# A change to a kernel

A Trainium2 kernel in raw Bass. Each change is traced through the code before it is run; then its result is given, and at the end why.

## The inputs

The reference program's inputs, by name, type and shape:

~~~text
x: float32 [8, 512, 256]
ctx_1024: float32 [8, 512, 256]
L0_xattn_Wq: float32 [256, 256]
L0_xattn_bq: float32 [256]
L0_xattn_Wk: float32 [256, 256]
L0_xattn_bk: float32 [256]
L0_xattn_Wv: float32 [256, 256]
L0_xattn_bv: float32 [256]
L0_xattn_Wo: float32 [256, 256]
L0_xattn_bo: float32 [256]
L0_ffn_W1: float32 [8, 1024, 256]
L0_ffn_b1: float32 [8, 1024]
L0_ffn_W2: float32 [8, 256, 1024]
L0_ffn_b2: float32 [8, 256]
~~~

## The kernel

This version passes the check below. Parts that the changes do not touch are left out, as marked.

~~~python
from contextlib import ExitStack
import concourse.bass as bass
from concourse import mybir
F32 = mybir.dt.float32
F32R = mybir.dt.float32r
ALU = mybir.AluOpType
ACT = mybir.ActivationFunctionType
AX = mybir.AxisListType
P = 128
B = 8
S = 512
D = 256
H = 16
HD = D // H
INTER = 1024
C = S // P
F = D // P
OC = INTER // P
QUADS = H // 4
UNITS = QUADS * 16
LEAD = 28
# ... lines 22 to 25 left out
HALF = 64
KN, KS = HALF - 1, HALF
PAIRS = H // 2
NATS = 3
# ... lines 30 to 46 stand in the diff
LAST_YT_BANKS = (4, 5)
LAST_Z_BANKS = (0, 3, 7, 2)
def xattn_ffn(nc, x, ctxT, wqT, bq, wkT, bk, wvT, bv, woT, bo, w1, b1, w2T, b2, out):
    with ExitStack() as stack:
        def sb(name, shape, dt=F32):
            return stack.enter_context(nc.sbuf_tensor(name, shape, dt))
        def pb(name):
            return stack.enter_context(nc.psum_tensor(name, [P, S], F32))
        def sem(name):
            return stack.enter_context(nc.semaphore(name))
        ident = sb("ident", [P, P])
# ... lines 58 to 62 left out
        w_hi = sb("w_hi", [P, 4, F, D], F32R)
        w_lo = sb("w_lo", [P, 4, F, D], F32R)
# ... lines 65 to 69 left out
        ctx_hi = sb("ctx_hi", [P, F, S], F32R)
        ctx_lo = sb("ctx_lo", [P, F, S], F32R)
        ctx_in = sb("ctx_in", [P, F, S])
        normed = sb("normed", [P, C, D])
        normedT_hi = sb("normedT_hi", [P, F, S], F32R)
        normedT_lo = sb("normedT_lo", [P, F, S], F32R)
# ... lines 76 to 78 left out
        rstd = [sb(f"rstd{i}", [P, C]) for i in range(2)]
        shift = [sb(f"shift{i}", [P, C]) for i in range(2)]
        hi = sb("hi", [P, 2, 2, S], F32R)
        lo = sb("lo", [P, 2, 2, S], F32R)
        qs = sb("qs", [P, PAIRS, S], F32R)
# ... lines 84 to 90 stand in the diff
        even_sum = sb("even_sum", [P, S])
        pair_ctx = sb("pair_ctx", [P, S])
        odd_sum = sb("odd_sum", [P, S])
        sums = sb("sums", [P, 32])
        inv_small = sb("inv_small", [P, 32])
        inv_sum = sb("inv_sum", [P, S])
        attnT_hi = sb("attnT_hi", [P, 2, S], F32R)
        attnT_lo = sb("attnT_lo", [P, 2, S], F32R)
        y = sb("y", [P, C, D])
        w1_in = sb("w1_in", [P, OC, D])
        w2_in = sb("w2_in", [P, OC, D])
        b1_in = sb("b1_in", [P, OC])
# ... lines 103 to 109 stand in the diff
        w_in = probs[0][:, :, :].rearrange("p w (f d) -> p w f d", f=F)
        st_bank = [pb("st0"), pb("st1")]
        nat_bank = [pb(f"nat{i}") for i in range(NATS)]
        pv_bank = pb("pv")
        misc = [pb("misc0"), pb("misc1")]
# ... lines 115 to 119 left out
        ffn_loaded = sem("ffn_loaded")
# ... lines 121 to 130 left out
        act_set = sem("act_set")
        st_done = sem("st_done")
        nat_done = sem("nat_done")
        pv_done = sem("pv_done")
# ... lines 135 to 140 stand in the diff
        yT_done = sem("yT_done")
        z_done = sem("z_done")
        w21_done = sem("w21_done")
        exp_done = sem("exp_done")
        xT_ready = sem("xT_ready")
        yT_ready = sem("yT_ready")
# ... lines 147 to 151 left out
        w21_hi_ready = sem("w21_hi_ready")
        w_hi_ready = sem("w_hi_ready")
        w_ready = sem("w_ready")
        even_out = sem("even_out")
# ... lines 156 to 166 stand in the diff
        y_ready = sem("y_ready")
        out_ready = sem("out_ready")
# ... lines 169 to 172 left out
        norm_ready = [sem("xnorm_ready"), sem("ynorm_ready")]
        v_stacked = sem("v_stacked")
        attn_ready = sem("attn_ready")
        ctx_ready = sem("ctx_ready")
# ... lines 177 to 188 left out
        last_wo = sem("last_wo")
        last_y = sem("last_y")
# ... lines 191 to 199 stand in the diff
            if not post and FIRST_LEAD + 2 * u < u + LEAD:
                return [(b, FIRST_LEAD + 2 * u + i) for i in range(2)]
            n = u + LEAD
# ... lines 203 to 208 stand in the diff
            if not (isinstance(value, int) and value <= 0):
                eng.wait_ge(s, value)
        def wait_apart(eng, s, value):
            wait(eng, s, value)
            if not isinstance(value, int):
                eng.sem_inc(passed[eng.engine], 1)
# ... lines 215 to 223 left out
        def _(sp):
            def load_x(b):
                sp.dma_start(x_in[:, :, :], x[b].rearrange("(p c) d -> p c d", c=C)).then_inc(x_loaded, 16)
# ... lines 227 to 236 left out
            def stack_quad(b, g):
                wait_apart(sp, st_done, UNITS * (b - 1) + 16 * g + 16)
                rows = slice(64 * (g % 2), 64 * (g % 2) + 64)
                for which, dst in ((1, ks), (0, qs)):
                    wait_apart(sp, lo_ready, 4 * b + QK_ORDER.index((which, g // 2)) + 1)
                    for s, halves in enumerate(SLOTS):
                        src = (hi, lo)[halves[which]]
# ... lines 244 to 250 stand in the diff
                             max_hi[:, :].bitcast(F32)).then_inc(max_rows, 16)
            def store_out(b, half):
                wait_apart(sp, out_ready, 2 * b + half + 1)
                sp.dma_start(out[b].rearrange("(p c) d -> p c d", c=C)[:, 2 * half:2 * half + 2, :],
                             y[:, 2 * half:2 * half + 2, :]).then_inc(stored, 16)
            def gather_sums(b, pair):
                n = 2 * b + pair
                wait_apart(sp, even_out, n + 1)
                wait_apart(sp, odd_copied, n + 1)
                wait_apart(sp, recip_ready, n)
                sp.dma_start(sums[0:64, :], even_sum[16:P:32, :]).then_inc(sums_in, 16)
                sp.dma_start(sums[64:P, :], odd_sum[0:P:32, :]).then_inc(sums_in, 16)
# ... lines 263 to 269 left out
            def spread_inverse(b, pair):
                n = 2 * b + pair
                wait_apart(sp, inv_saved, 32 * n + 32)
                wait_apart(sp, attn_ready, n)
                sp.dma_start(inv_sum[:, :],
                             inv_dram.rearrange("j t s -> (j t) s").unsqueeze(1).to_broadcast([8, HD, S]))\
# ... lines 276 to 284 stand in the diff
                    wait_apart(sp, w21_done, 2 * b)
                    wait_apart(sp, b2_part_ready, b)
                    load_ffn(b)
# ... lines 288 to 312 stand in the diff
            load_x(0)
            load_ctx(0)
            load_w(WK, wkT, const_qk)
            sp.dma_start(bqk[:, 1, :], bk).then_inc(const_qk, 16)
            load_w(WQ, wqT, const_qk)
# ... lines 318 to 341 left out
        def _(pe):
            mm = nc.tensor.matmul
            def stay_warm(n, bank):
                for _ in range(n):
                    mm(misc[bank][:, 0:P], ones[:, :], ident[:, :], start=True, stop=True)
            def nat(b, n):
                g, c, (jj, jp) = n // 16, n % 16 // 4, NAT_HEADS[n % 4]
# ... lines 349 to 357 stand in the diff
                if u % 16 == 0:
                    wait(pe, max_rows, 16 * (4 * b + g + 1))
                wait(pe, exp_done, UNITS * b + u - (2 if not prep and u >= LAST_ST + 2 else 1))
                mm(st_of(u, prep)[:, :], ks[rows, 2 * g + jj, kc * P:(kc + 1) * P], qs[rows, 2 * g + jj, :],
                   start=True, stop=True).then_inc(st_done, 1)
            def pv(b, n):
# ... lines 364 to 372 left out
                for j in range(4):
                    last = mm(pv_bank[32 * j:32 * j + 32, :], vs[:, kc, 4 * g + j, :],
                              probs[n % 2][:, j, :], start=(kc == 0), stop=(kc == 3),
                              tile_position=(0, 32 * j), skip_group_check=True)
                last.then_inc(pv_done, 1)
            def product(dst, left, right, start=True, stop=True):
                for n, (i, j) in enumerate(((0, 0), (1, 0), (0, 1))):
                    last = mm(dst, left[i], right[j], start=start and n == 0, stop=stop and n == 2)
                return last
# ... lines 382 to 402 stand in the diff
                last = product(misc[bank][:, :], halves((w_hi, w_lo), ALL, w, f, slice(m * P, (m + 1) * P)),
# ... lines 404 to 412 stand in the diff
                                   halves((w_hi, w_lo), ALL, WV, f, ALL), start=(f == 0), stop=(f == F - 1))
                if c % 2:
                    last.then_inc(v_done, 1)
# ... lines 416 to 535 stand in the diff
                            pv(b - 1, 15)
                    jobs(b, u, post, prep)
# ... lines 538 to 540 left out
            pe.wait_ge(ctx_ready, 1)
# ... lines 542 to 550 left out
            for i in (2, 3):
                for f in range(F):
                    qk(0, i, FIRST_BANKS[i], f)
            pe.wait_ge(w_ready, 3)
            for c in range(C):
                v(0, c, 6 + c // 2)
            pe.wait_ge(lo_ready, 4)
# ... lines 558 to 568 stand in the diff
            pv(LAST, 15)
            pe.wait_ge(last_comb, 1)
            pe.wait_ge(exp_done, UNITS * B)
            for c in range(C):
                last = mm(misc[LAST_SUMS_BANK][:, 8 * c:8 * c + 8], odd_sum[:, c * P:(c + 1) * P],
# ... lines 574 to 588 stand in the diff
            for c in range(C):
                wo_part(misc[LAST_WO_BANKS[c]][:, 0:D], c, 1).then_inc(last_wo, 1)
            pe.wait_ge(b2_part_ready, B)
            pe.wait_ge(w21_ready, B)
# ... lines 593 to 608 left out
        def _(act):
# ... lines 610 to 615 left out
            def xT_copy(b, f, bank):
                wait(act, xT_done, 2 * b + f + 1)
                wait(act, z_done, 2 * (b - 2))
                wait(act, qk_done, 4 * b)
                act.activation(normedT_hi[:, f, :], misc[bank][:, :], ACT.Copy).then_inc(xT_hi, 1)
            def yT_copy(b, f, bank, prep):
                wait(act, yT_done, 2 * b + f + 1)
                wait(act, qk_done, 4 * (b + 2) if prep else 0)
                wait(act, z_done, 2 * b)
                act.activation(normedT_hi[:, f, :], misc[bank][:, :], ACT.Copy).then_inc(yT_hi, 1)
# ... lines 626 to 643 left out
            def odd_quad(b, pair):
                n = 2 * b + pair
                wait(act, pv_done, 16 * b + 8 * pair + 8)
                wait(act, sums_in, 32 * n)
                act.activation(odd_sum[:, :], pv_bank[:, :], ACT.Copy).then_inc(odd_copied, 1)
            def normalise(which, b, src, c0, c1):
                wait(act, rstd_ready[which], b + 1)
                for c in range(c0, c1):
                    act.activation(normed[:, c, :], src[:, c, :], ACT.Identity, bias=shift[which][:, c:c + 1],
                                   scale=rstd[which][:, c:c + 1]).then_inc(norm_ready[which], 1)
            def b2_copy(b):
# ... lines 655 to 670 stand in the diff
                wait(act, qk_done, 4 * b)
                act.activation(ctx_hi[:, :, :], ctx_in[:, :, :], ACT.Copy).then_inc(ctx_hi_ready, 1)
            def attn_split(b, pair):
                n = 2 * b + pair
                wait(act, divided, n + 1)
                wait(act, wo_done, 2 * b)
                act.activation(attnT_hi[:, pair, :], pair_ctx[:, :], ACT.Copy).then_inc(attn_hi_ready, 1)
            def turn(b, post, prep, load):
# ... lines 679 to 685 stand in the diff
                    if prep:
                        if u == 6:
                            wait(act, xT_done, 2 * (b + 1))
# ... lines 689 to 727 stand in the diff
            act.wait_ge(dve_set, 1)
            act.wait_ge(const_qk, CONSTS_QK)
            act.activation(w_hi[:, WK], w_in[:, WK], ACT.Copy).then_inc(w_hi_ready, 1)
            ctx_split(0)
            act.activation(w_hi[:, WQ], w_in[:, WQ], ACT.Copy, scale=SCALE).then_inc(w_hi_ready, 1)
            act.activation(bqk[:, 0, :], bq_in[:, :], ACT.Copy, scale=SCALE).then_inc(act_set, 1)
# ... lines 734 to 737 left out
            xT_copy(0, 1, 3)
            hi_half(0, 1, FIRST_BANKS[1])
            act.wait_ge(const_in, CONSTS)
            act.activation(w_hi[:, WV], w_in[:, WV], ACT.Copy).then_inc(w_hi_ready, 1)
# ... lines 742 to 748 stand in the diff
            ctx_split(1)
            turns(act, turn)
            w21_copy(LAST)
            attn_split(LAST, 1)
            act.wait_ge(yT_done, 2 * LAST)
# ... lines 754 to 757 left out
        def _(dve):
            def row_max(b, n):
                g = n // 16
                wait(dve, nat_done, UNITS * b + n + 1)
# ... lines 762 to 774 stand in the diff
                    dve.bn_stats(stats[which][:, c, :], src[:, c, :]).then_inc(stat_done[which], 1)
            def aggregate(which, b):
                wait(dve, stat_done[which], 4 * b + 4)
                wait_apart(dve, norm_ready[which], 4 * b)
                for c in range(C):
                    dve.bn_aggr(mean_var[which][:, c, :], stats[which][:, c, :]).then_inc(aggr_done[which], 1)
            def lo_half(b, i, bank):
                which, m = QK_ORDER[i]
# ... lines 783 to 786 left out
            def rest(dst, src, hi_part, done):
                dve.tensor_tensor(dst, src, hi_part.bitcast(F32), ALU.subtract).then_inc(done, 1)
            def xT_rest(b, f, bank):
                wait(dve, xT_hi, 2 * b + f + 1)
                wait(dve, qk_done, 4 * b)
                wait(dve, z_done, 2 * (b - 2))
                rest(normedT_lo[:, f, :], misc[bank][:, :], normedT_hi[:, f, :], xT_ready)
            def yT_rest(b, f, bank, prep):
                wait(dve, yT_hi, 2 * b + f + 1)
                wait(dve, qk_done, 4 * (b + 2) if prep else 0)
                wait(dve, z_done, 2 * b)
                rest(normedT_lo[:, f, :], misc[bank][:, :], normedT_hi[:, f, :], yT_ready)
# ... lines 799 to 806 stand in the diff
                                         w_hi[:, w].bitcast(F32), ALU.mult, ALU.subtract).then_inc(w_ready, 1)
            def v_copy(b, half, bank):
                wait(dve, v_done, 2 * b + half + 1)
                wait(dve, v_stacked, 4 * b)
                dve.tensor_tensor(v_nat[:, 2 * half:2 * half + 2, :],
                                  misc[bank][:, :].rearrange("p (c d) -> p c d", c=2), bv_all[:, :, :].to_broadcast([P, 2, D]),
                                  ALU.add).then_inc(v_ready, 1)
            def odd_quad(b, pair):
                n = 2 * b + pair
                wait(dve, odd_copied, n + 1)
                wait(dve, even_masked, n + 1)
                wait(dve, attn_ready, n)
                dve.scalar_tensor_tensor(pair_ctx[:, :], pv_bank[:, :], half_hi[:, 0:1], even_ctx[:, :],
                                         ALU.mult, ALU.add).then_inc(odd_out, 1)
# ... lines 821 to 825 left out
            def y_half(b, half, bank):
# ... lines 827 to 833 left out
            def out_half(b, half, bank):
                wait(dve, z_done, 2 * b + half + 1)
                wait(dve, yb_ready, b + 1)
                dve.tensor_tensor(y[:, 2 * half:2 * half + 2, :],
                                  misc[bank][:, :].rearrange("p (c d) -> p c d", c=2),
# ... lines 839 to 844 stand in the diff
                    if u >= 56 and load:
                        u0, row = 56, b + 2
                    if u0 is not None:
                        if u == u0:
                            wait(dve, x_loaded, 16 * (row + 1))
                        if u in (u0, u0 + 1):
                            c = 2 * (u - u0)
# ... lines 852 to 896 stand in the diff
            dve.tensor_reduce(half_lo[:, :], halves[:, 0], AX.XY, ALU.add).then_inc(dve_set, 1)
            dve.tensor_reduce(half_hi[:, :], halves[:, 1], AX.XY, ALU.add).then_inc(dve_set, 1)
# ... lines 899 to 912 left out
            w_rest(WV)
            lo_half(0, 2, FIRST_BANKS[2])
            w_rest(WO)
            lo_half(0, 3, FIRST_BANKS[3])
# ... lines 917 to 925 stand in the diff
            dve.scalar_tensor_tensor(odd_sum[:, :], pv_bank[:, :], half_lo[:, 0:1], odd_sum[:, :],
                                     ALU.mult, ALU.add).then_inc(last_comb, 1)
            dve.wait_ge(even_masked, 2 * B)
            dve.wait_ge(attn_ready, 2 * LAST + 1)
# ... lines 930 to 967 left out
        def _(pool):
# ... lines 969 to 989 left out
            def divide(b, pair):
                n = 2 * b + pair
                wait(pool, inv_ready, 16 * n + 16)
                wait(pool, odd_out, n + 1)
                pool.tensor_tensor(pair_ctx[:, :], pair_ctx[:, :], inv_sum[:, :], ALU.mult).then_inc(divided, 1)
# ... lines 995 to 1034 left out
            def turn(b, post, prep, load):
                if not post:
                    inverse_root(0, b + 1)
# ... lines 1038 to 1055 stand in the diff
                if load:
                    inverse_root(0, b + 2)
                add_bo(b)
            pool.memset(ident[:, :], 0.0).then_inc(pool_set, 1)
# ... lines 1060 to 1109 left out
~~~

## The check

Each version is built for the chip and then run in the instruction-level simulator with its race detector on. The run must end, and the outputs must be finite and agree with the reference within bounds. A version can fail by a data race, a semaphore race, a deadlock, NaN or inf, wrong values, a read of memory that it has not written, or a refusal by the build. The simulator fills memory that was never written with NaN and refuses most reads of bytes that still belong to an earlier tile.

## Change 1, to the kernel above

~~~diff
--- before.py
+++ after.py
@@ -30,17 +30,26 @@
 LAST = B - 1
 B2_STEPS = 11
 WQ, WK, WV, WO = range(4)
-ATTN_SPLIT = 59
+ATTN_SPLIT = 58
 ST_HEADS = ((0, 0), (0, 1), (1, 0), (1, 1))
 NAT_HEADS = ((0, 1), (0, 0), (1, 1), (1, 0))
 STACKS = 2 * len(SLOTS) * 16
 QK_ORDER = ((1, 0), (1, 1), (0, 0), (0, 1))
-QK_UNITS = (8, 9, 15, 16, 17, 19, 20, 21)
 QK_BANKS = (0, 1, 0, 1)
 FIRST_BANKS = (0, 1, 4, 5)
-W21_UNITS = ((29, 31, 32, 33, 34, 35, 36, 37), (51, 53, 55, 57, 59, 60, 61, 63))
+RING = UNITS + QUADS
+STEPS = ((0, 0), (0, 1), (1, 0), (1, 1))
+K_UNITS = (4, 5, 7, 8)
+XT_UNITS = (12, 13)
+Q_UNITS = (16, 17, 19, 20)
+B2_UNIT = 22
+WO_UNITS = (24, 25, 27, 28)
+V_UNITS = (32, 33, 35, 36)
+YT_UNITS = (39, 40)
 Z_UNITS = (44, 45, 47, 48)
-HALF_UNITS = (10, 17, 20, 22)
+W21_UNITS = ({51: (0, 1), 52: (2, 3), 53: (4, 5), 55: (6, 7)},
+             {56: (0,), 57: (1, 2), 59: (3, 4), 60: (5,), 61: (6,), 63: (7,)})
+HALF_UNITS = (9, 10, 21, 22)
 LAST_ST = 42
 LAST_WO_BANKS = (4, 5, 6, 1)
 LAST_SUMS_BANK, LAST_INV_BANK = 2, 3
@@ -84,7 +93,7 @@
         ks = sb("ks", [P, PAIRS, S], F32R)
         v_nat = sb("v_nat", [P, C, D])
         vs = sb("vs", [P, C, H, 32])
-        neg_max = sb("neg_max", [P, 2, 16])
+        neg_max = sb("neg_max", [P, 2, P])
         max_hi = sb("max_hi", [16, P], F32R)
         probs = [sb(f"probs{i}", [P, 4, S]) for i in range(2)]
         even_ctx = sb("even_ctx", [P, S])
@@ -103,7 +112,6 @@
         b2_in = sb("b2_in", [1, D])
         b2_part = sb("b2_part", [P, 5, D])
         b2_all = sb("b2_all", [P, D])
-        w21_half = sb("w21_half", [P, D])
         w21_hi = sb("w21_hi", [P, F, D], F32R)
         w21_lo = sb("w21_lo", [P, F, D], F32R)
         inv_dram = nc.dram_tensor("inv_dram", (4, 2, S), F32, kind="Internal").ap()
@@ -135,6 +143,7 @@
         maxT_done = sem("maxT_done")
         xT_done = sem("xT_done")
         qk_done = sem("qk_done")
+        half_done = {job: sem(f"{job}_half_done") for job in ("k", "xT", "q", "wo", "v", "yT", "z", "w21")}
         v_done = sem("v_done")
         wo_done = sem("wo_done")
         b2_done = sem("b2_done")
@@ -156,11 +165,9 @@
         even_masked = sem("even_masked")
         odd_copied = sem("odd_copied")
         b2_ready = sem("b2_ready")
-        w21_first = sem("w21_first")
         w21_ready = sem("w21_ready")
         max_done = sem("max_done")
         lo_ready = sem("lo_ready")
-        max_ready = sem("max_ready")
         v_ready = sem("v_ready")
         odd_out = sem("odd_out")
         recip_ready = sem("recip_ready")
@@ -191,9 +198,13 @@
         last_norm = sem("last_norm")
         last_z = sem("last_z")
         passed = {e.engine: sem(f"passed_{n}") for e, n in
-                  ((nc.sync, "sp"), (nc.vector, "dve"), (nc.gpsimd, "pool"))}
-        def nat_of(n):
-            return nat_bank[n % NATS if n < UNITS - 1 else 1]
+                  ((nc.sync, "sp"), (nc.vector, "dve"), (nc.gpsimd, "pool"), (nc.tensor, "pe"))}
+        def at_nat(n):
+            return n + n // 16
+        def at_maxT(g):
+            return 17 * g + 16
+        def ring(at):
+            return nat_bank[at % NATS]
         def st_of(u, prep):
             return (st_bank + nat_bank)[u % 3] if not prep and u >= LAST_ST else st_bank[u % 2]
         def nats_of(b, u, post, prep):
@@ -203,6 +214,11 @@
             if n < UNITS:
                 return [(b, n)]
             return [(b + 1, n - UNITS)] if prep else []
+        def maxT_of(b, u, prep):
+            n = u + LEAD
+            if n % 16 or (n > UNITS and not prep):
+                return None
+            return (b, n // 16 - 1) if n <= UNITS else (b + 1, (n - UNITS) // 16 - 1)
         CONSTS_QK = 4 * 16
         CONSTS = 4 * 16
         def wait(eng, s, value):
@@ -244,7 +260,7 @@
                         sp.dma_start(dst[s:P:4, 2 * g:2 * g + 2, :].bitcast(F32),
                                      src[rows, which, g // 2, :].bitcast(F32)).then_inc(stacked[g], 16)
             def store_max(b, g):
-                wait_apart(sp, max_ready, 4 * b + g + 1)
+                wait_apart(sp, max_done, RING * b + at_maxT(g) + 1)
                 wait_apart(sp, st_done, UNITS * (b - 1) + 16 * g + 16)
                 dst = qs[KN:P:HALF, 2 * g:2 * g + 2, :].bitcast(F32)
                 sp.dma_start(dst.rearrange("a h (c t) -> a (h c) t", c=C),
@@ -276,9 +292,12 @@
                     .then_inc(inv_ready, 16)
             def turn(b, post, prep, load):
                 if post:
+                    stack_quad(b, 3)
                     gather_sums(b - 1, 1)
-                    stack_quad(b, 3)
                 store_max(b, 1)
+                if load:
+                    wait_apart(sp, norm_ready[0], 4 * (b + 2))
+                    load_x(b + 2)
                 if post:
                     save_inverse(b - 1, 1)
                     spread_inverse(b - 1, 1)
@@ -288,25 +307,23 @@
                 if prep:
                     stack_quad(b + 1, 0)
                 store_max(b, 2)
+                if prep:
+                    stack_quad(b + 1, 1)
+                gather_sums(b, 0)
                 if load:
-                    wait_apart(sp, norm_ready[0], 4 * (b + 2))
-                    load_x(b + 2)
                     wait_apart(sp, v_done, 2 * (b + 2))
                     wait_apart(sp, qk_done, 4 * (b + 2))
                     load_ctx(b + 2)
-                if prep:
-                    stack_quad(b + 1, 1)
-                gather_sums(b, 0)
                 store_max(b, 3)
                 save_inverse(b, 0)
+                spread_inverse(b, 0)
+                if prep:
+                    stack_quad(b + 1, 2)
                 if post:
                     store_out(b - 1, 0)
-                spread_inverse(b, 0)
-                if post:
                     store_out(b - 1, 1)
                 load_y(b)
                 if prep:
-                    stack_quad(b + 1, 2)
                     store_max(b + 1, 0)
             def load_w(which, src, done):
                 sp.dma_start(w_in[:, which], src.rearrange("(f p) d -> p f d", p=P)).then_inc(done, 16)
@@ -349,9 +366,16 @@
                 rows = slice(HALF * jp, HALF * jp + KN)
                 if n % 16 == 0:
                     wait(pe, stacked[g], STACKS * (b + 1))
-                wait(pe, max_done, UNITS * b + {0: -3, 1: 0, 2: -1, UNITS - 1: n - 1}.get(n, n - 2))
-                mm(nat_of(n)[:, :], qs[rows, 2 * g + jj, c * P:(c + 1) * P], ks[rows, 2 * g + jj, :],
+                at = at_nat(n)
+                wait(pe, max_done, RING * b + {0: -1, 1: 0, 2: -2}.get(at, at - 2))
+                mm(ring(at)[:, :], qs[rows, 2 * g + jj, c * P:(c + 1) * P], ks[rows, 2 * g + jj, :],
                    start=True, stop=True).then_inc(nat_done, 1)
+            def maxT(b, g, rows):
+                at = at_maxT(g)
+                wait_apart(pe, max_done, RING * b + at)
+                cols = slice(rows.start, rows.stop)
+                return nc.tensor.transpose(ring(at)[:, cols],
+                                           neg_max[rows, g % 2, :], ident[rows, cols])
             def st(b, u, prep):
                 g, kc, (jj, jp) = u // 16, u % 16 // 4, ST_HEADS[u % 4]
                 rows = slice(HALF * jp, HALF * jp + KS)
@@ -382,21 +406,29 @@
             def halves(pair, *index):
                 return [t[index] for t in pair]
             ALL = slice(None)
+            TILES = (slice(0, HALF), slice(HALF, P))
+            TERMS = ((0, 0), (1, 0), (0, 1))
+            def order(phase):
+                return (0, 1) if phase == 0 else (1, 0)
+            def crossed(job, count, phase):
+                if phase == 1:
+                    wait(pe, half_done[job], count)
             def transposeT(bank, f, done):
                 for c in range(C):
                     last = nc.tensor.transpose(misc[bank][:, c * P:(c + 1) * P],
                                                normed[:, c, f * P:(f + 1) * P], ident[:, :])
                 last.then_inc(done, 1)
+            def transposed(phase, job, done):
+                for c in range(C):
+                    for t in order(phase):
+                        f, rows = t ^ phase, TILES[t]
+                        last = nc.tensor.transpose(misc[f][:, c * P + HALF * t:c * P + HALF * t + HALF],
+                                                   normed[rows, c, f * P:(f + 1) * P], ident[rows, rows])
+                        if c == C - 1:
+                            last.then_inc(done if phase else half_done[job], 1)
             def xT(b, f, bank):
                 wait(pe, norm_ready[0], 4 * b + 4)
                 transposeT(bank, f, xT_done)
-            def yT(b, f, bank):
-                wait(pe, norm_ready[1], 4 * b + 4)
-                transposeT(bank, f, yT_done)
-            def maxT(b, g, bank):
-                wait(pe, max_done, UNITS * b + 16 * g + 16)
-                nc.tensor.transpose(misc[bank][0:16, 0:P], neg_max[:, g % 2, :],
-                                    ident[:, :]).then_inc(maxT_done, 1)
             def qk(b, i, bank, f):
                 which, m = QK_ORDER[i]
                 src, w = ((normedT_hi, normedT_lo), WQ) if which == 0 else ((ctx_hi, ctx_lo), WK)
@@ -404,9 +436,31 @@
                                halves(src, ALL, f, ALL), start=(f == 0), stop=(f == F - 1))
                 if f == F - 1:
                     last.then_inc(qk_done, 1)
+            def qk_step(which, phase, f):
+                src, w = ((normedT_hi, normedT_lo), WQ) if which == 0 else ((ctx_hi, ctx_lo), WK)
+                for n, (i, j) in enumerate(TERMS):
+                    for t in order(phase):
+                        m, rows = t ^ phase, TILES[t]
+                        last = mm(misc[m][:, :], (w_hi, w_lo)[i][rows, w, f, m * P:(m + 1) * P], src[j][rows, f, :],
+                                  start=(phase == 0 and f == 0 and n == 0), stop=(phase == 1 and f == F - 1 and n == 2))
+                        if f == F - 1 and n == 2:
+                            last.then_inc(qk_done if phase else half_done["qk"[which]], 1)
+            def rows_step(job, lefts, rights, phase, s, done):
+                for f in range(F):
+                    for n, (i, j) in enumerate(TERMS):
+                        for t in order(phase):
+                            half, rows = t ^ phase, TILES[t]
+                            c = 2 * half + s
+                            last = mm(misc[half][:, s * D:(s + 1) * D], lefts[i][rows, f, c * P:(c + 1) * P],
+                                      rights[j](rows, f), start=(phase == 0 and s == 0 and f == 0 and n == 0),
+                                      stop=(phase == 1 and s == 1 and f == F - 1 and n == 2), skip_group_check=True)
+                            if s == 1 and f == F - 1 and n == 2:
+                                last.then_inc(done if phase else half_done[job], 1)
+            def weight(w):
+                return [lambda rows, f, part=part: part[rows, w, f, :] for part in (w_hi, w_lo)]
+            def merged():
+                return [lambda rows, f, part=part: part[rows, f, :] for part in (w21_hi, w21_lo)]
             def v(b, c, bank):
-                if c == 0:
-                    wait(pe, ctx_ready, b + 1)
                 for f in range(F):
                     last = product(misc[bank][:, (c % 2) * D:(c % 2 + 1) * D],
                                    halves((ctx_hi, ctx_lo), ALL, f, slice(c * P, (c + 1) * P)),
@@ -416,120 +470,104 @@
             def wo_part(dst, c, f):
                 return product(dst, halves((attnT_hi, attnT_lo), ALL, f, slice(c * P, (c + 1) * P)),
                                halves((w_hi, w_lo), ALL, WO, f, ALL), start=(f == 0), stop=(f == F - 1))
-            def wo_(b, c, bank):
-                if c == 0:
-                    wait(pe, attn_ready, 2 * b + 2)
-                for f in range(F):
-                    last = wo_part(misc[bank][:, (c % 2) * D:(c % 2 + 1) * D], c, f)
-                if c % 2:
-                    last.then_inc(wo_done, 1)
             def b2sum(b, bank):
                 wait(pe, b2_part_ready, b + 1)
                 mm(misc[bank][:, 0:D], ones[:, :], b2_part[:, 0, :], start=True, stop=True).then_inc(b2_done, 1)
             def z_part(dst, c, f, start):
                 return product(dst, halves((normedT_hi, normedT_lo), ALL, f, slice(c * P, (c + 1) * P)),
                                halves((w21_hi, w21_lo), ALL, f, ALL), start=start, stop=(f == F - 1))
-            def z(b, c, bank):
-                if c == 0:
-                    wait(pe, yT_ready, 2 * b + 2)
-                    wait(pe, w21_ready, b + 1)
-                for f in range(F):
-                    last = z_part(misc[bank][:, (c % 2) * D:(c % 2 + 1) * D], c, f, f == 0)
-                if c % 2:
-                    last.then_inc(z_done, 1)
-            def w21_part(b, n, bank):
+            def w21_part(n, bank):
                 f, o = n // OC, n % OC
-                if n == 0:
-                    wait(pe, ffn_loaded, 64 * (b + 1))
                 last = mm(misc[bank][:, 0:D], w1_in[:, o, f * P:(f + 1) * P], w2_in[:, o, :],
                           start=(o == 0), stop=(o == OC - 1))
                 if o == OC - 1:
                     last.then_inc(w21_done, 1)
+            def w21_step(phase, o):
+                for t in order(phase):
+                    f, rows = t ^ phase, TILES[t]
+                    last = mm(misc[f][:, 0:D], w1_in[rows, o, f * P:(f + 1) * P], w2_in[rows, o, :],
+                              start=(phase == 0 and o == 0), stop=(phase == 1 and o == OC - 1))
+                    if o == OC - 1:
+                        last.then_inc(w21_done if phase else half_done["w21"], 1)
             def jobs(b, u, post, prep):
-                if prep:
-                    if u == 0:
-                        wait(pe, max_ready, 4 * b + 1)
-                        wait(pe, w21_first, b + (0 if post else 1))
-                    if u in (0, 1):
-                        v(b + 1, u, 1)
-                    if u == 3:
+                if prep and u in K_UNITS:
+                    phase, f = STEPS[K_UNITS.index(u)]
+                    if u == K_UNITS[0]:
+                        wait(pe, w21_ready, b if post else 1)
+                        wait(pe, v_ready, 2 * b + 2)
+                        wait(pe, ctx_ready, b + 2)
+                    if f == 0:
+                        crossed("k", 2 * b + 2, phase)
+                    qk_step(1, phase, f)
+                if prep and u in XT_UNITS:
+                    phase = XT_UNITS.index(u)
+                    if phase == 0:
+                        wait(pe, lo_ready, 4 * b + 6)
+                        wait(pe, norm_ready[0], 4 * b + 8)
+                    crossed("xT", 2 * b + 2, phase)
+                    transposed(phase, "xT", xT_done)
+                if prep and u in Q_UNITS:
+                    phase, f = STEPS[Q_UNITS.index(u)]
+                    if u == Q_UNITS[0]:
+                        wait(pe, xT_ready, 2 * b + 4)
+                    if f == 0:
+                        crossed("q", 2 * b + 2, phase)
+                    qk_step(0, phase, f)
+                if post and u in WO_UNITS:
+                    phase, half = STEPS[WO_UNITS.index(u)]
+                    if u == WO_UNITS[0]:
+                        wait(pe, b2_ready, b)
+                        wait(pe, lo_ready, 4 * b + 8 if prep else 0)
+                        wait(pe, attn_ready, 2 * b)
+                    if half == 0:
+                        crossed("wo", 2 * b, phase)
+                    rows_step("wo", (attnT_hi, attnT_lo), weight(WO), phase, half, wo_done)
+                if prep and u in V_UNITS:
+                    phase, half = STEPS[V_UNITS.index(u)]
+                    if u == V_UNITS[0]:
+                        wait(pe, y_ready, 2 * b if post else 0)
+                        wait(pe, lo_ready, 4 * b + 8)
+                    if half == 0:
+                        crossed("v", 2 * b + 2, phase)
+                    rows_step("v", (ctx_hi, ctx_lo), weight(WV), phase, half, v_done)
+                if post and u in YT_UNITS:
+                    phase = YT_UNITS.index(u)
+                    if phase == 0:
+                        wait(pe, v_ready, 2 * b + 4 if prep else 0)
+                        wait(pe, y_ready, 2 * b)
+                        wait(pe, norm_ready[1], 4 * b)
+                    crossed("yT", 2 * b, phase)
+                    transposed(phase, "yT", yT_done)
+                if post and u in Z_UNITS:
+                    phase, half = STEPS[Z_UNITS.index(u)]
+                    if u == Z_UNITS[0]:
+                        wait(pe, yT_ready, 2 * b)
                         wait(pe, w21_ready, b)
-                    if u in (3, 4):
-                        v(b + 1, u - 1, 0)
-                if u == 7:
-                    wait(pe, max_ready, 4 * b + 1)
-                    wait(pe, v_ready, 2 * b + 3 if prep else 0)
-                    maxT(b, 1, 1)
-                if prep:
-                    if u == 11:
-                        wait(pe, max_ready, 4 * b + 2)
-                        xT(b + 1, 0, 1)
-                    if u == 12:
-                        wait(pe, lo_ready, 4 * b + 5)
-                        xT(b + 1, 1, 0)
-                    if u in QK_UNITS:
-                        i, f = QK_UNITS.index(u) // 2, QK_UNITS.index(u) % 2
-                        if u == QK_UNITS[0]:
-                            wait(pe, v_ready, 2 * b + 4)
-                        if i in (1, 2) and f == 0:
-                            wait(pe, xT_ready, 2 * b + 2 + i)
-                        if i == 3 and f == 0:
-                            wait(pe, lo_ready, 4 * b + 6)
-                        qk(b + 1, i, QK_BANKS[i], f)
-                if u == 23:
-                    wait(pe, lo_ready, 4 * b + 7 if prep else 0)
-                    wait(pe, w21_ready, b)
-                    maxT(b, 2, 0)
-                if post:
-                    if u == 24:
-                        wait(pe, lo_ready, 4 * b + 8 if prep else 0)
-                        wait(pe, max_ready, 4 * b + 2)
-                    if u in (24, 25):
-                        wo_(b - 1, u - 24, 1)
-                    if u == 27:
-                        wait(pe, max_ready, 4 * b + 3)
-                    if u in (27, 28):
-                        wo_(b - 1, u - 25, 0)
-                    if u == 31:
-                        wait(pe, y_ready, 2 * b)
-                        b2sum(b - 1, 0)
-                if post and u in W21_UNITS[0]:
-                    n = W21_UNITS[0].index(u)
-                    if n == 0:
-                        wait(pe, y_ready, 2 * b - 1)
-                    w21_part(b, n, 1)
-                if post:
-                    if u == 36:
-                        wait(pe, b2_ready, b)
-                        yT(b - 1, 0, 0)
-                    if u == 39:
-                        wait(pe, w21_first, b + 1)
-                        yT(b - 1, 1, 1)
-                if u == 40:
-                    wait(pe, yT_ready, 2 * b - 1 if post else 0)
-                    wait(pe, max_ready, 4 * b + 3)
-                    maxT(b, 3, 0)
-                if post and u in Z_UNITS:
-                    c = Z_UNITS.index(u)
-                    if c == 0:
-                        wait(pe, max_ready, 4 * b + 4)
-                    z(b - 1, c, c // 2)
-                if u in W21_UNITS[1]:
-                    n = W21_UNITS[1].index(u)
-                    if n == 0:
-                        wait(pe, out_ready, 2 * b - 1 if post else 0)
-                        wait(pe, max_ready, 4 * b + 4)
-                    w21_part(b, OC + n, 0)
-                if u == 54 and prep:
-                    wait(pe, out_ready, 2 * b if post else 0)
-                    wait(pe, w21_first, b + 1)
-                    maxT(b + 1, 0, 1)
+                    if half == 0:
+                        crossed("z", 2 * b, phase)
+                    rows_step("z", (normedT_hi, normedT_lo), merged(), phase, half, z_done)
+                for phase in range(2):
+                    for o in W21_UNITS[phase].get(u, ()) if post else ():
+                        if phase == 0 and o == 0:
+                            wait(pe, out_ready, 2 * b)
+                            wait(pe, ffn_loaded, 64 * (b + 1))
+                        if o == 0:
+                            crossed("w21", 2 * b, phase)
+                        w21_step(phase, o)
             def turn(b, post, prep, load):
                 for u in range(UNITS):
+                    turned = maxT_of(b, u, prep)
+                    if turned:
+                        maxT(*turned, TILES[1])
                     st(b, u, prep)
                     for row, n in nats_of(b, u, post, prep):
                         nat(row, n)
+                    if turned:
+                        maxT(*turned, TILES[0]).then_inc(maxT_done, 1)
                     if u % 4 == 2:
+                        if post and u == B2_UNIT:
+                            wait(pe, lo_ready, 4 * b + 7 if prep else 0)
+                            b2sum(b - 1, 0)
                         if u > 4:
                             pv(b, u // 4 - 1)
                         elif post:
@@ -558,11 +596,13 @@
             pe.wait_ge(dve_set, 5)
             pe.wait_ge(v_ready, 2)
             for n in range(FIRST_LEAD):
+                if n == 16:
+                    maxT(0, 0, slice(0, P)).then_inc(maxT_done, 1)
                 nat(0, n)
-                if n < OC:
-                    w21_part(0, n, 1)
-                if n == 17:
-                    maxT(0, 0, 0)
+                if n == 0:
+                    pe.wait_ge(ffn_loaded, 64)
+                if n < F * OC:
+                    w21_part(n, n // OC)
             pe.wait_ge(rows_set, 2)
             pe.wait_ge(ones_in, 16)
             turns(pe, turn)
@@ -574,15 +614,17 @@
                           pick[:, :, :].rearrange("p j t -> p (j t)"), start=True, stop=True)
             last.then_inc(last_sums, 1)
             pe.wait_ge(attn_ready, 2 * LAST + 1)
-            pe.wait_ge(max_done, UNITS * B)
+            pe.wait_ge(max_done, RING * B)
             pe.wait_ge(out_ready, 2 * LAST)
-            for c in range(C):
+            for c in range(C - 1):
                 wo_part(misc[LAST_WO_BANKS[c]][:, 0:D], c, 0)
             pe.wait_ge(last_recip, 1)
             for c in range(C):
                 last = mm(misc[LAST_INV_BANK][:, c * P:(c + 1) * P],
                           even_sum[:, c * P:(c + 1) * P], ident[:, :], start=True, stop=True)
             last.then_inc(last_inv, 1)
+            pe.wait_ge(w21_ready, B)
+            wo_part(misc[LAST_WO_BANKS[C - 1]][:, 0:D], C - 1, 0)
             pe.wait_ge(odd_out, 2 * B)
             stay_warm(10, 7)
             pe.wait_ge(last_attn, 1)
@@ -655,16 +697,11 @@
                 wait(act, b2_done, b + 1)
                 wait(act, yb_ready, b)
                 act.activation(b2_all[:, :], misc[0][:, 0:D], ACT.Copy).then_inc(b2_ready, 1)
-            def w21_copy_first(b):
-                wait(act, w21_done, 2 * b + 1)
-                wait(act, w21_ready, b)
-                act.activation(w21_half[:, :], misc[1][:, 0:D], ACT.Copy).then_inc(w21_first, 1)
             def w21_copy(b):
                 wait(act, z_done, 2 * b)
-                wait(act, w21_first, b + 1)
-                act.activation(w21_hi[:, 0, :], w21_half[:, :], ACT.Copy).then_inc(w21_hi_ready, 1)
                 wait(act, w21_done, 2 * b + 2)
-                act.activation(w21_hi[:, 1, :], misc[0][:, 0:D], ACT.Copy).then_inc(w21_hi_ready, 1)
+                for f in range(F):
+                    act.activation(w21_hi[:, f, :], misc[f][:, 0:D], ACT.Copy).then_inc(w21_hi_ready, 1)
             def ctx_split(b):
                 wait(act, ctx_loaded, 16 * (b + 1))
                 wait(act, v_done, 2 * b)
@@ -679,7 +716,7 @@
                 for u in range(UNITS):
                     exp(b, u, prep)
                     if post:
-                        if u == 0:
+                        if u == 0 and not (isinstance(b, int) and b == 1):
                             w21_copy(b - 1)
                         if u == 3:
                             odd_quad(b - 1, 1)
@@ -689,39 +726,34 @@
                             wait(act, yT_done, 2 * (b - 1) if post else 0)
                         if u in (6, 7):
                             normalise(0, b + 1, x_in, 2 * (u - 6), 2 * (u - 6) + 2)
-                        if u in (12, 13):
-                            f = u - 12
-                            xT_copy(b + 1, f, 1 - f)
+                        if u in (14, 15):
+                            xT_copy(b + 1, u - 14, u - 14)
                         if u in HALF_UNITS:
                             i = HALF_UNITS.index(u)
                             hi_half(b + 1, i, QK_BANKS[i])
+                    if post and u == 18:
+                        attn_split(b - 1, 1)
                     if u in (19, 51):
                         even_quad(b, u // 32)
-                    if u in (22, 54):
+                    if post and u == 23:
+                        b2_copy(b - 1)
+                    if u in (24, 54):
                         mask_even(b, u // 32)
                     if not prep and u == 57:
                         wait(act, sums_in, 32 * (2 * b + 1))
                         act.activation(odd_sum[:, :], even_sum[:, :], ACT.Copy,
                                        scale=half_hi[:, 0:1]).then_inc(last_even, 1)
+                    if u == 35:
+                        odd_quad(b, 0)
                     if post:
-                        if u == 32:
-                            b2_copy(b - 1)
-                        if u == 33:
+                        if u == 36:
                             wait(act, xT_done, 2 * (b + 2) if prep else 0)
                             wait(act, yT_done, 2 * (b - 1))
-                        if u in (33, 34):
-                            normalise(1, b - 1, y, 2 * (u - 33), 2 * (u - 33) + 2)
-                        if u == 37:
-                            yT_copy(b - 1, 0, 0, prep)
-                    if u == 35:
-                        odd_quad(b, 0)
-                    if post and u == 38:
-                        w21_copy_first(b)
-                    if post and u == 40:
-                        yT_copy(b - 1, 1, 1, prep)
-                    if post and u == 21:
-                        attn_split(b - 1, 1)
-                    if load and u == 43:
+                        if u in (36, 37):
+                            normalise(1, b - 1, y, 2 * (u - 36), 2 * (u - 36) + 2)
+                        if u in (41, 42):
+                            yT_copy(b - 1, u - 41, u - 41, prep)
+                    if load and u == 50:
                         ctx_split(b + 2)
                     if u == ATTN_SPLIT:
                         attn_split(b, 0)
@@ -742,7 +774,7 @@
             hi_half(0, 2, FIRST_BANKS[2])
             act.activation(w_hi[:, WO], w_in[:, WO], ACT.Copy).then_inc(w_hi_ready, 1)
             hi_half(0, 3, FIRST_BANKS[3])
-            w21_copy_first(0)
+            w21_copy(0)
             act.wait_ge(dve_set, 4)
             act.wait_ge(w_ready, 4)
             act.wait_ge(ctx_loaded, 32)
@@ -762,13 +794,13 @@
                 if n % 16 == 0:
                     wait(dve, maxT_done, 4 * b + g - 1)
                 jj, jp = NAT_HEADS[n % 4]
-                at = 8 * jp + 4 * jj + n % 16 // 4
-                dve.tensor_reduce(neg_max[:, g % 2, at:at + 1], nat_of(n)[:, :], AX.X, ALU.max,
+                col = 8 * jp + 4 * jj + n % 16 // 4
+                dve.tensor_reduce(neg_max[:, g % 2, col:col + 1], ring(at_nat(n))[:, :], AX.X, ALU.max,
                                   negate=True).then_inc(max_done, 1)
-            def max_halves(b, g, bank):
+            def max_row(b, g):
                 wait(dve, maxT_done, 4 * b + g + 1)
                 wait(dve, max_rows, 16 * (4 * b + g))
-                dve.tensor_copy(max_hi[:, :], misc[bank][0:16, 0:P]).then_inc(max_ready, 1)
+                dve.tensor_copy(max_hi[:, :], ring(at_maxT(g))[0:16, 0:P]).then_inc(max_done, 1)
             def statistics(which, b, src, c0, c1):
                 wait(dve, aggr_done[which], 4 * b)
                 for c in range(c0, c1):
@@ -799,8 +831,8 @@
             def w21_rest(b):
                 wait(dve, w21_hi_ready, 2 * b + 2)
                 wait(dve, z_done, 2 * b)
-                dve.tensor_tensor(w21_lo[:, 0, :], w21_half[:, :], w21_hi[:, 0, :].bitcast(F32), ALU.subtract)
-                rest(w21_lo[:, 1, :], misc[0][:, 0:D], w21_hi[:, 1, :], w21_ready)
+                dve.tensor_tensor(w21_lo[:, 0, :], misc[0][:, 0:D], w21_hi[:, 0, :].bitcast(F32), ALU.subtract)
+                rest(w21_lo[:, 1, :], misc[1][:, 0:D], w21_hi[:, 1, :], w21_ready)
             def w_rest(w):
                 wait(dve, w_hi_ready, (WK, WQ, WV, WO).index(w) + 1)
                 dve.scalar_tensor_tensor(w_lo[:, w], w_in[:, w], SCALE if w == WQ else 1.0,
@@ -839,6 +871,9 @@
                                   y[:, 2 * half:2 * half + 2, :], ALU.add).then_inc(out_ready, 1)
             def turn(b, post, prep, load):
                 for u in range(UNITS):
+                    turned = maxT_of(b, u, prep)
+                    if turned:
+                        max_row(*turned)
                     for row, n in nats_of(b, u, post, prep):
                         row_max(row, n)
                     u0, row = (0, b + 1) if not post else (None, None)
@@ -852,45 +887,35 @@
                             statistics(0, row, x_in, c, c + 2)
                         if u == u0 + 2:
                             aggregate(0, row)
+                    if post and u == 1 and not (isinstance(b, int) and b == 1):
+                        w21_rest(b - 1)
                     if post:
                         if u == 3:
                             odd_quad(b - 1, 1)
                         if u == 11:
                             invert(b - 1, 1)
-                    if prep and u in (3, 5):
-                        v_copy(b + 1, (u - 3) // 2, (5 - u) // 2)
-                    if post and u == 1:
-                        w21_rest(b - 1)
-                    if u == 8:
-                        max_halves(b, 1, 1)
-                    if prep and u in (13, 14):
-                        xT_rest(b + 1, u - 13, 14 - u)
-                    if post and u in (38, 41):
-                        f = (u - 38) // 3
-                        yT_rest(b - 1, f, f, prep)
                     if prep and u in HALF_UNITS:
                         i = HALF_UNITS.index(u)
                         lo_half(b + 1, i, QK_BANKS[i])
-                    if u == 24:
-                        max_halves(b, 2, 0)
+                    if prep and u in (14, 15):
+                        xT_rest(b + 1, u - 14, u - 14)
                     if post:
-                        if u in (26, 29):
-                            half = (u - 26) // 3
-                            y_half(b - 1, half, 1 - half)
-                        if u == 30:
+                        if u in (29, 30):
+                            y_half(b - 1, u - 29, u - 29)
+                        if u == 31:
                             aggregate(1, b - 1)
                     if u == 35:
                         odd_quad(b, 0)
-                    if u == 41:
-                        max_halves(b, 3, 0)
-                    if post and u in (46, 49):
-                        half = (u - 46) // 3
-                        out_half(b - 1, half, half)
-                    if u == 44:
+                    if prep and u in (37, 38):
+                        v_copy(b + 1, u - 37, u - 37)
+                    if post and u in (42, 43):
+                        yT_rest(b - 1, u - 42, u - 42, prep)
+                    if u == 45:
                         invert(b, 0)
-                    if u == 55 and prep:
-                        max_halves(b + 1, 0, 1)
+                    if post and u in (49, 50):
+                        out_half(b - 1, u - 49, u - 49)
             dve.memset(ones[:, :], 1.0).then_inc(dve_set, 1)
+            dve.memset(neg_max[:, :, :], 0.0)
             dve.memset(ks[:, :, :].bitcast(F32), 0.0).then_inc(dve_set, 1)
             dve.wait_ge(pool_set, 3)
             halves = ident[:, :].rearrange("p (j h d) -> p h j d", j=4, h=2)
@@ -917,9 +942,10 @@
             v_copy(0, 0, 6)
             v_copy(0, 1, 7)
             for n in range(FIRST_LEAD):
+                if n == 16:
+                    max_row(0, 0)
                 row_max(0, n)
-                if n == 18:
-                    max_halves(0, 0, 0)
+            w21_rest(0)
             turns(dve, turn)
             dve.wait_ge(pv_done, 16 * B)
             dve.wait_ge(last_even, 1)
@@ -1038,18 +1064,16 @@
                 if post:
                     v_stack(b, 3)
                     divide(b - 1, 1)
-                if prep:
-                    v_stack(b + 1, 0)
-                if post:
                     attn_rest(b - 1, 1)
                     inverse_root(1, b - 1)
                     add_b2(b - 1)
                 if prep:
+                    v_stack(b + 1, 0)
                     v_stack(b + 1, 1)
+                b2_parts(b)
+                divide(b, 0)
                 if load:
                     ctx_rest(b + 2)
-                b2_parts(b)
-                divide(b, 0)
                 attn_rest(b, 0)
                 if prep:
                     v_stack(b + 1, 2)
~~~

### Trace

1. The diff in order.
   - Constants: `ATTN_SPLIT` becomes 58, a `RING` count of 68 is added, jobs get new unit lists, and `HALF_UNITS` moves.
   - Buffers: `neg_max` widens to [P,2,P] and `w21_half` goes.
   - Semaphores: `half_done` (8) and a PE `passed` are added; `w21_first` and `max_ready` go.
   - `at_nat`, `at_maxT`, `ring` and `maxT_of` put the max transpose into the three nat banks.
   - SP: `store_max` waits on `max_done`, and the turn is reordered.
   - PE: `nat` and `maxT` get new waits; jobs become 64-row tiles in two phases on misc 0 and 1; the prologue computes all of w21 for row 0; the tail waits on `w21_ready` before the fourth output projection.
   - ACT: w21 copies and the order of the turn change.
   - DVE: `max_row`, a memset of `neg_max`, and a new turn order.
   - Pool: the turn is reordered.

2. Space. `neg_max` grows from 128 to 1024 bytes per partition and `w21_half` returns 1024, so the net is 128 bytes less.

3. Ring banks. In a row, nat n has at = n + n//16 and maxT g has 17g+16, so 64+4 = 68 indices, and `max_done` rises once for each.
   - at=3 waits for 1, so index 0 (bank 0) has been read. at=34 waits for 32, so 31 (bank 1) has been read.
   - 68%3 = 2, so the next row starts afresh. at=0 (bank 0) follows 66 and waits RING*b-1, which covers 66. at=1 follows 67 and waits RING*b. at=2 follows 65 and waits RING*b-2, which covers 65.
   - The three special values are exact.

4. Max transpose contents. Does `transpose` read unwritten columns 16..127 of `neg_max`? `dve.memset(neg_max[:, :, :], 0.0)` stands first on DVE, and PE waits for later DVE increments; the DVE queue is strict FIFO. Output partitions 0..15 hold the 16 columns and columns 0..127 the partitions, so `ring(at_maxT(g))[0:16, 0:P]` is right. Slot g%2 is rewritten only after `maxT_done` 4b+g-1, when transpose g-2 is done.

5. The two halves of `maxT` write one bank from different row tiles. The Trainium skill (PSUM page) makes two row tiles in one bank a collision if simultaneous. `maxT_of` gives u = 4, 20, 36, 52.
   - At u=4 the issue order is: the rows 64..127 transpose, st(4), nat 32, the rows 0..63 transpose.
   - st(4) has `ST_HEADS[0]`, jp=0, rows 0..62, and 512 moving columns. nat 32 has jp=1. The second half streams through the same rows as st(4), behind its 512 columns, while the first half streams 64.
   - The TensorE page has matmuls start and complete in program order, so the increment on the second half covers the first. No semaphore separates the halves, only this intervening work. A residual risk remains.

6. Prologue catch-up. In turn 0, `FIRST_LEAD + 2 * u` pairs are issued, while `maxT_of(0, 4)` needs `max_done` 33, meaning nats through 31 already issued. That needs FIRST_LEAD+8 >= 32. The value of `FIRST_LEAD` is left out. At 24 or more it fits exactly or with slack; below 24 PE would wait on its own later nats. The printed lines do not decide it.

7. Two-phase jobs. In phase 0, t=0 writes misc 0 and t=1 writes misc 1; phase 1 swaps them.
   - `crossed` waits for both tiles' last increments: K, xT, Q and V in turn b wait 2b+2, having run b+1 times; wo, yT, z and w21 run from turn 1 and wait 2b. `"qk"[which]` gives q for 0 and k for 1.
   - `rows_step` sets start only on the first write of each bank; the s=1 columns find cleared bits and overwrite. Phase 1 then accumulates.
   - In phase 1, order (1,0) increments for half 0 first, matching the readers' counts.

8. Reuse of misc 0/1.
   - K waits `w21_ready` b and `v_ready` 2b+2. xT waits both K halves, Q waits `xT_ready`.
   - `b2sum` at 22 waits `lo_ready` 4b+7, the reader of bank 0. WO waits `lo_ready` 4b+8 and `b2_ready`.
   - V waits `y_ready`, yT waits `v_ready`, z waits `yT_ready`, and w21 waits `out_ready`.
   - In the last turn `lo_ready` is 0. What orders `b2sum` after `w21_rest(6)` at DVE u=1? nat 50 in the same unit waits `max_done` for at=50, a row max behind that rest on the FIFO; ACT's copy at u=0 precedes `exp_done` 21. Closed.

9. w21. The prologue issues 16 parts into banks 0 and 1 after `ffn_loaded` 64; `w21_copy(0)` and `w21_rest(0)` follow. Turn 1 must skip both by `isinstance(b, int) and b == 1`; how `turns` passes b=1 is left out, and the guard is sound only if that turn is peeled. Turn 1 computes row 1 at 51..63, copied in turn 2.

10. Circular waits.
   - SP's `load_x(b+2)` waits for ACT units 6 and 7, which need none of its later work. `save_inverse(b-1,1)` needs DVE unit 11; `spread_inverse` then feeds Pool `divide`, then ACT 18, then Pool `attn_rest`, before PE 24.
   - `load_ctx` before `store_max(b,3)` needs `v_done` at PE 36, while st(48) needs that store: clear.
   - Pool does `divide(b,0)` before `ctx_rest`, so ACT 58 is fed. Pool's `inverse_root(1,b-1)` needs DVE 31 and precedes ACT 36.
   - `stack_quad(b+1,2)` needs st 47, and `store_out` needs DVE 49 and 50, both before unit 52.

11. Last turn. `st_of` takes nat bank 0 from u=44. nat 63 is at=66, bank 0; `maxT(7,3)` at u=36 waits for 67 and so covers it. The tail needs 68*8 = 544, the true total.
   - `w21_ready` B now precedes the fourth projection; ACT's `w21_copy(LAST)` follows its turns. DVE's last rest lies in left-out lines; `last_inv` is already given by then.

12. Weighing. No printed line gives a certain fault. The riskiest new access is the split `maxT` into one bank, closed by st(u) on the same rows between the halves; next come `FIRST_LEAD` and the DVE tail, both left out, where a deadlock would show. The forecast is a pass.

Verdict before the run: it passes the check (chance of passing: 66 in 100).

### Result

The version failed with a data race.

~~~text
PsumBankConflict: PSUM bank conflict (core 0): PE WRITE(nat0) and the earlier PE WRITE(nat0) both use PSUM bank 2, partitions 0-31, and nothing orders them: the earlier instruction is PE instruction #134 and engine PE is only synchronized with PE instructions through #133. PSUM collision: two Tensor Engine matmuls from different row tiles (stationary operands at SBUF partitions 64 and 0, tiling mode 64x128) write the same PSUM bank quadrant (partitions 0-127 and 0-127) without ordering. The PE array runs different row tiles of one tiling mode concurrently; on trn2 this is NRT error 1004 (PSUM_COLLISION) at 4 or more fp32 columns per matmul and silently wrong sums at 1-2 columns.
Prior Instruction I-821 :  PE Matmult wait:S[max_done]>=33 out=[dt.float32@nat0_set+64:[[512, 128], [1, 64]]] in=[dt.float32@ident_set+8256:[[128, 64], [1, 64]], dt.float32@neg_max_set+16512:[[256, 64], [1, 128]]] start_tensor_calc=True stop_tensor_calc=True is_transpose=True tile_size=(64, 128) tile_position=(64, 0) 
Current Instruction I-828 :  PE Matmult wait:S[max_done]>=33 out=[dt.float32@nat0_set:[[512, 128], [1, 64]]] in=[dt.float32@ident_set:[[128, 64], [1, 64]], dt.float32@neg_max_set+128:[[256, 64], [1, 128]]] start_tensor_calc=True stop_tensor_calc=True is_transpose=True tile_size=(64, 128) tile_position=(0, 0)  update:S[maxT_done]++1
~~~

## Trying a fix

Step 5 found this. PE instruction #134 is `maxT(*turned, TILES[1])` at u=4, stationary partitions 64; I-828 is the `TILES[0]` half in `nat0`. Both wait only for `max_done` 33. The second half needs the first's completion; a semaphore keeps the 64-row tiles.

~~~diff
--- before.py
+++ after.py
@@ -144,5 +144,5 @@
         xT_done = sem("xT_done")
         qk_done = sem("qk_done")
-        half_done = {job: sem(f"{job}_half_done") for job in ("k", "xT", "q", "wo", "v", "yT", "z", "w21")}
+        half_done = {job: sem(f"{job}_half_done") for job in ("k", "xT", "q", "wo", "v", "yT", "z", "w21", "maxT")}
         v_done = sem("v_done")
         wo_done = sem("wo_done")
@@ -559,9 +559,10 @@
                     turned = maxT_of(b, u, prep)
                     if turned:
-                        maxT(*turned, TILES[1])
+                        maxT(*turned, TILES[1]).then_inc(half_done["maxT"], 1)
                     st(b, u, prep)
                     for row, n in nats_of(b, u, post, prep):
                         nat(row, n)
                     if turned:
+                        wait(pe, half_done["maxT"], 4 * turned[0] + turned[1])
                         maxT(*turned, TILES[0]).then_inc(maxT_done, 1)
                     if u % 4 == 2:
~~~

The prologue transposes row 0, group 0 whole, so the first split pair is (0, 1) and waits for 1; every later pair waits for 4b+g, exactly the first halves issued so far. The awaited half always stands earlier in PE order, so no cycle arises. The phased jobs already cross banks through `half_done`. The new risks are one more semaphore and a fault hidden in later turns or left-out lines; a pass is more likely than not. Chance of passing: 77 in 100.

The patched version passed the check.

The run confirms that waiting for the first half's completion removes the conflict, and that the check accepts the added semaphore; the patched version was not run on a chip. The patch cures the fault and keeps the 64-row tiles. It gives up the possible overlap of the second half with the first. The phased jobs already wait between their phases, so no further printed place needs mending.

## Why change 1 failed

The deciding rule is in the message and in the Trainium skill's PSUM page: different row tiles may not write one bank at once, and software must order them. Before the change one whole-height `maxT` in a single row tile needed no such order. On a chip simultaneous writes would collide (1004, 64 columns each). Whether the intervening `st` already keeps them apart no run shows, so harm is unclear.

The trace in hindsight. Step 5 went wrong. It found the pair and wrote "No semaphore separates the halves, only this intervening work", then left it as "A residual risk remains", and step 12 called it closed by `st(u)`. It assumed that streaming length and in-order completion order two row tiles' writes. The PSUM page asks for synchronization between row tiles, and TensorE's in-order starts and completions still let matmuls overlap. The diff's own `crossed` waits on `half_done` between phases, and no like wait stands between the halves of `maxT`; that showed the gap before the run.

Step 8 has a wrong name: it calls at=50 a row max; nat 50 is at 53 and waits for `max_done` 51 in its row. Index 50 is the max row of g=2, which DVE copies at u=20, still behind `w21_rest` at u=1, so that conclusion holds.

Two smaller slips changed no conclusion. Step 5 gives st(4) rows 0..62, but `st` uses `KS` = 64 and so takes rows 0..63; the 63 rows of `KN` belong to `nat`. Step 4 puts the memset of `neg_max` first on DVE, but it is second, after the memset of `ones`.

Step 12's possible deadlocks did not appear: the patched version leaves those lines untouched and ends.

To carry over. When two row tiles of one tiling mode write the same PSUM bank quadrant, as after a full-height transpose or matmul is split, look for a semaphore wait that puts the second tile's write after the first's completion, directly or through a reader that waited for it, or for an explicit drain between them; other matmuls issued between them are not that order.
